# A change to a kernel

A Trainium2 kernel in raw Bass. Each change is traced through the code before it is run; then its result is given, and at the end why.

## The inputs

From the reference program:

~~~python
kernel_name = 'mk_vit_tower_cls_d1_tok_img1024_r4_1972a4'
~~~

The reference program's inputs, by name, type and shape:

~~~text
x: float32 [32, 64, 256, 4]
cls_tok: float32 [1, 1, 256]
L0_tok_Wq_w: float32 [64, 64]
L0_tok_Wq_b: float32 [64]
L0_tok_Wk_w: float32 [64, 64]
L0_tok_Wk_b: float32 [64]
L0_tok_Wv_w: float32 [64, 64]
L0_tok_Wv_b: float32 [64]
L0_tok_w_bias: float32 [256, 256]
L0_tok_out_w: float32 [256, 256]
L0_tok_out_b: float32 [256]
L0_tok_ln_g: float32 [256]
L0_tok_ln_b: float32 [256]
L0_tok_local_mask: bool [256, 256]
L0_attn_Wq: float32 [256, 256]
L0_attn_Wkv: float32 [256, 1280]
L0_attn_Wout: float32 [1024, 256]
L0_ffn_g1: float32 [256]
L0_ffn_Wq: float32 [256, 256]
L0_ffn_Wdkv: float32 [256, 128]
L0_ffn_Wuk: float32 [128, 256]
L0_ffn_Wuv: float32 [128, 256]
L0_ffn_Wo: float32 [256, 256]
L0_ffn_g2: float32 [256]
L0_ffn_gate_w: float32 [256, 8]
L0_ffn_w1: float32 [8, 256, 512]
L0_ffn_w2: float32 [8, 512, 256]
~~~

## The kernel

This version passes the check below. Parts that the changes do not touch are left out, as marked.

~~~python
from contextlib import ExitStack
import numpy as np
import concourse.bass as bass
from concourse import mybir
class Names:
    pass
F32 = mybir.dt.float32
F32R = mybir.dt.float32r
BF16 = mybir.dt.bfloat16
U8 = mybir.dt.uint8
I32 = mybir.dt.int32
U32 = mybir.dt.uint32
# ... lines 13 to 15 left out
P = 128
F, L, H = 64, 256, 4
MODEL = F * H
KT = MODEL // P
LT = L // P
SEQ = L + 1
HEADS, DK, DV = 16, 16, 64
PAIRS = HEADS // 2
GROUPS = HEADS // 4
QCOLS = L + 2
# ... lines 26 to 32 stand in the diff
MASKED = -1e30
CROWS = 80
ROOT_GUESS = 0x5F3759DF
ROOT_STEPS = 12
TINY = 1e-36
def sbuf(nc, ctx, name, shape, dt=F32):
    return ctx.enter_context(nc.sbuf_tensor(name, shape, dt))
# ... lines 40 to 42 left out
def sems(nc, ctx, *names):
    held = [nc.alloc_semaphore(n) for n in names]
    ctx.callback(release, nc, held)
    return held
def power(pool, out, x, exponent):
    e = exponent[0:out.shape[0], :]
    while len(e.shape) < len(out.shape):
        e = e.unsqueeze(len(e.shape))
    return pool.tensor_tensor(out, x, e.to_broadcast(list(out.shape)), ALU.pow)
def load_constants(nc, v, a):
    with ExitStack() as ctx:
# ... lines 54 to 76 left out
        sums = sbuf(nc, ctx, "c_sums", [P, 5, HEADS])
# ... lines 78 to 83 left out
        ps = ctx.enter_context(nc.psum_tensor("ps0", [P, 8, 512], F32))
# ... lines 85 to 93 left out
        def _(sp):
# ... lines 95 to 111 left out
            for hh in range(2):
                rows = slice(hh * F, (hh + 1) * F)
# ... lines 114 to 134 left out
        def _(pool):
# ... lines 136 to 155 left out
            pool.affine_select(out=v.ident[:], in_=v.ident[:], compare_op=ALU.not_equal, fill=1.0, base=0,
                               pattern=[[-1, P]], channel_multiplier=1).then_inc(tables, 1)
# ... lines 158 to 160 left out
            pool.affine_select(out=v.causal_q[:], in_=v.causal_q[:], compare_op=ALU.is_ge, fill=MASKED, base=0,
                               pattern=[[0, 2], [-1, P]], channel_multiplier=1).then_inc(tables, 1)
            pool.affine_select(out=v.causal_k[:], in_=v.causal_k[:], compare_op=ALU.is_ge, fill=MASKED, base=1,
                               pattern=[[-1, 2], [1, P + 1]], channel_multiplier=-1).then_inc(tables, 1)
            pool.affine_select(out=onesel[:], in_=onesel[:], compare_op=ALU.not_equal, fill=1.0, base=-DK,
                               pattern=[[-32, 4]], channel_multiplier=1).then_inc(tables, 1)
            pool.affine_select(out=v.blk4[:], in_=v.blk4[:], compare_op=ALU.is_ge, fill=0.0, base=0,
                               pattern=[[-32, 4]], channel_multiplier=1).then_inc(tables, 1)
            pool.wait_ge(tables, 7)
            pool.affine_select(out=v.blk4[:], in_=v.blk4[:], compare_op=ALU.is_ge, fill=0.0, base=31,
                               pattern=[[32, 4]], channel_multiplier=-1).then_inc(tables, 1)
            pool.wait_ge(tables, 8)
            for r in range(3):
                pool.affine_select(out=mask80[:], in_=mask80[:], compare_op=ALU.not_equal, fill=1.0, base=-32 * r,
                                   pattern=[[-1, HEADS], [0, DV]], channel_multiplier=1).then_inc(tables, 1)
# ... lines 176 to 198 left out
        def _(act):
# ... lines 200 to 214 left out
        def _(dve):
# ... lines 216 to 309 left out
        def _(pe):
# ... lines 311 to 335 left out
def mixer_and_attention(nc, v, a, nb):
    with ExitStack() as ctx:
# ... lines 338 to 351 left out
        xh = sbuf(nc, ctx, "xh", [P, KT, L], F32R)
        xl = sbuf(nc, ctx, "xl", [P, KT, L], F32R)
# ... lines 354 to 377 left out
        R = sbuf(nc, ctx, "R", [P, 2, 2, LT, L])
# ... lines 379 to 394 left out
        ps = ctx.enter_context(nc.psum_tensor("psA", [P, 8, 512], F32))
# ... lines 396 to 406 left out
        (sim_done, relu_done, prob_done, av_done, o_copied, o_sq, o_ss, ss_done, cleared) = sems(
            nc, ctx, "sim_done", "relu_done", "prob_done", "av_done", "o_copied", "o_sq", "o_ss", "ss_done", "cleared")
# ... lines 409 to 419 left out
        VPIECES = ((0, 0, 4), (0, 1, 5), (1, 0, 7), (1, 1, 4))
# ... lines 421 to 1184 left out
def class_tokens(nc, v, a, nb):
    NP = PAIRS * nb
    NT = NP // P
    with ExitStack() as ctx:
# ... lines 1189 to 1196 left out
        on = sbuf(nc, ctx, "b_on", [P, PAIRS, nb])
# ... lines 1198 to 1210 left out
        base = sbuf(nc, ctx, "b_base", [nb, MODEL])
        ps = ctx.enter_context(nc.psum_tensor("psB", [P, 8, 512], F32))
# ... lines 1213 to 1223 left out
        def _(sp):
# ... lines 1225 to 1227 left out
            rows = a.bs[0:nb * SEQ].rearrange("(n s) d -> n s d", s=SEQ)[:, 0, :]
# ... lines 1229 to 1232 left out
        def _(pool):
# ... lines 1234 to 1249 left out
            pool.affine_select(out=v.lower[:], in_=v.lower[:], compare_op=ALU.is_gt, fill=0.0, base=0,
                               pattern=[[1, NEXP], [-1, NEXP]], channel_multiplier=0)
            pool.affine_select(out=v.earlier[:], in_=v.earlier[:], compare_op=ALU.is_gt, fill=0.0, base=0,
                               pattern=[[1, P]], channel_multiplier=-1)
        @block.scalar
        def _(act):
# ... lines 1256 to 1261 left out
        def _(dve):
# ... lines 1263 to 1305 left out
        def _(pe):
# ... lines 1307 to 1341 left out
def latent_attention(nc, v, a, nb):
    with ExitStack() as ctx:
# ... lines 1344 to 1356 left out
        cT = sbuf(nc, ctx, "m_cT", [P, SEQ])
# ... lines 1358 to 1361 left out
        own = sbuf(nc, ctx, "m_own", [P, GROUPS, 4])
        ownp = sbuf(nc, ctx, "m_ownp", [P, GROUPS, 4])
        add = sbuf(nc, ctx, "m_add", [P, 2, LT, 4, DK + 1])
# ... lines 1365 to 1370 left out
        on = sbuf(nc, ctx, "m_on", [P, LT, MODEL])
        oT = sbuf(nc, ctx, "m_oT", [P, KT, L])
        x = sbuf(nc, ctx, "m_x", [P, LT, MODEL])
        base = sbuf(nc, ctx, "m_base", [P, LT, MODEL])
        pad = a.bs.shape[0] - nb * SEQ
        zparts = max(n for n in range(1, P + 1) if pad % n == 0)
        zrow = sbuf(nc, ctx, "m_zrow", [P, pad // zparts * MODEL])
        rsq = sbuf(nc, ctx, "r_sq", [P, LT, MODEL])
        ms = sbuf(nc, ctx, "r_ms", [P, 3, LT])
        tn, idx = v.tn, v.idx
        idle_no = sbuf(nc, ctx, "m_idle_no", [P, 1], I32)
        idle_rows = sbuf(nc, ctx, "m_idle_rows", [P, ROW])
        zT = sbuf(nc, ctx, "r_zT", [P, KT, L])
        lg = sbuf(nc, ctx, "r_lg", [P, LT, NEXP])
        mx = sbuf(nc, ctx, "r_mx", [P, LT])
        gt = sbuf(nc, ctx, "r_gt", [P, LT, NEXP, NEXP])
        eqm = sbuf(nc, ctx, "r_eqm", [P, LT, NEXP, NEXP])
        rank = sbuf(nc, ctx, "r_rank", [P, LT, NEXP])
# ... lines 1389 to 1393 left out
        ex = sbuf(nc, ctx, "r_ex", [P, LT])
        es = sbuf(nc, ctx, "r_es", [P, LT])
# ... lines 1396 to 1398 left out
        ps = ctx.enter_context(nc.psum_tensor("psC", [P, 8, 512], F32))
        w_loaded, idle_row, idle_clear = sems(nc, ctx, "m_w_loaded", "m_idle_row", "m_idle_clear")
        (pad_done, preset, h2_loaded, vl_done, stored, ln_stats, rooted, y_done, kept, hn_done, hn_T, hT_done, lat_done,
         cT_done, k_done, k_copied, v_done, v_copied, q_done, q_copied, kcls_done, pool_step) = sems(
# ... lines 1403 to 1405 left out
        (s_done, max_done, nm_done, qx_done, t_done, own_done, own_exp, exp_done, vl_ready, pv_done, o_copied, back_done,
         rec_done, on_done, on_turned, oT_done, wo_done, x_done, base_done, add_done, ow_done) = sems(
# ... lines 1408 to 1410 left out
        (x_sq, rms, r_rooted, z_done, z_copied, z_turned, zT_done, lg_done, lg_read, rank_step, ranked, chosen, eb_done,
         ex_done, counted, placed, slot_step, gate_step, slots, rows_out) = sems(
# ... lines 1413 to 1434 left out
        def _(sp):
            def load_h2(j, d, loaded):
                need(sp, h2_loaded, loaded)
                sp.dma_start(h2[:, d].rearrange("p t n -> p (t n)"),
                             a.hs[bass.ds(j, 1)].rearrange("n p m -> p (n m)")).then_inc(h2_loaded, 16)
            def results(i, done):
                sp.wait_ge(base_done, done)
                sp.dma_start(bs_rows[bass.ds(i, 1)].rearrange("n (t p) d -> p (n t) d", p=P),
                             base[:]).then_inc(stored, 16)
            def sample(i, d, before, behind):
                at = (i, i + 2, i - 1, 2 * i + 2, 16 * i + 32)
                if not isinstance(i, int):
                    at = [sp.snap(n) for n in at]
                now, two, back, kept_at, h2_at = at
# ... lines 1449 to 1451 left out
                if before:
                    results(back, now)
            def last(i, d):
                results(i, i + 1)
            w1_rows = a.w1.rearrange("e (k p) n -> p (e k) n", p=P)
            w2_rows = a.w2.rearrange("e (m p) d -> p (e m) d", p=P)
            w1_raw = v.w1raw[:].rearrange("p e (k n) -> p (e k) n", k=KT)
            w2_raw = v.w2raw[:].rearrange("p e (m d) -> p (e m) d", m=MT)
            n_parts = NEXP * KT
            turns = (nb - 6) // 2
            def load_weights(n):
                two = 2 * n if isinstance(n, int) else sp.snap(2 * n)
                sp.dma_start(w1_raw[:, bass.ds(n, 1)], w1_rows[:, bass.ds(n, 1)]).then_inc(w_loaded, 16)
                sp.dma_start(w2_raw[:, bass.ds(two, 2)], w2_rows[:, bass.ds(two, 2)]).then_inc(w_loaded, 16)
            sp.wait_ge(pad_done, 1)
            sp.dma_start(a.bs[nb * SEQ:nb * SEQ + pad].rearrange("(p r) d -> p (r d)", p=zparts),
                         zrow[0:zparts, 0:pad // zparts * MODEL]).then_inc(stored, 16)
            load_h2(0, 0, 0)
            load_h2(1, 1, 16)
            sp.wait_ge(idle_row, 2)
            for n in range(v.idle_rows // P):
                r = NEXP * v.rows_e + n * P
                sp.dma_start(v.xg[r:r + P], idle_rows[:]).then_inc(idle_clear, 16)
            for i in range(3):
                sample(i, i % 2, i, 2)
                if turns + i < n_parts:
                    load_weights(turns + i)
            with sp.Fori(0, turns) as n:
                sample(2 * n + 3, 1, 3, 2)
# ... lines 1481 to 1486 left out
            sp.wait_ge(idle_clear, 16 * (v.idle_rows // P))
# ... lines 1488 to 1490 left out
        def _(pool):
# ... lines 1492 to 1494 left out
            def keep(j, d):
                need(pool, base_done, j - 1)
                pool.wait_ge(y_done, LT * j + LT)
                pool.sem_inc(pool_step, 1)
# ... lines 1499 to 1503 left out
            def token_copy(i, e):
                pool.wait_ge(z_done, LT * i)
                pool.sem_inc(pool_step, 1)
                pool.tensor_copy(tn[:, e, 1, :, 0:MODEL], tn[:, e, 0, :, 0:MODEL]).then_inc(z_copied, 1)
                for s in range(2):
                    pool.tensor_copy(tn[:, e, s, :, MODEL + 1],
                                     v.token[:, bass.ds(i - 1, 1)].rearrange("p a t -> p (a t)")).then_inc(z_copied, 1)
            def scatter(i, d, pieces=range(2 * LT)):
                first = isinstance(i, int) and i == 2
                rows = slice(0, nb if first else P)
# ... lines 1514 to 1517 left out
                for n in range(2) if first else pieces:
# ... lines 1519 to 1521 left out
                    pool.sem_inc(pool_step, 1)
                    pool.indirect_dma_start(
                        v.xg, bass.IndirectOffsetOnAxis(ap=idx[rows, d, s, t:t + 1], axis=0),
                        tn[rows, d, s, t], None).then_inc(rows_out, 16)
# ... lines 1526 to 1547 left out
            pool.memset(both[:], 0.0).then_inc(preset, 1)
            pool.memset(vlast[:, :, :, DK:DK + 1], 1.0).then_inc(preset, 1)
            pool.memset(add[:], 0.0).then_inc(preset, 1)
            pool.memset(zrow[:], 0.0).then_inc(pad_done, 1)
            pool.memset(idle_rows[:], 0.0)
            pool.iota(idle_no[:], pattern=[[0, 1]], base=v.out_rows - P, channel_multiplier=1).then_inc(idle_row, 1)
            pool.wait_ge(idle_row, 1)
            pool.tensor_copy(idle_rows[:, MODEL + 1:MODEL + 2], idle_no[:]).then_inc(idle_row, 1)
            roots(0)
            keep(0, 0)
            roots(1)
            samples(pool, sample, last)
            pool.wait_ge(rows_out, sent(nb - 2) + 32)
        @block.scalar
        def _(act):
            def copy_turned(j):
                act.wait_ge(hn_T, j + 1)
                act.activation(hT[:], ps[:, BA, :].rearrange("p (k n) -> p k n", k=KT), ACT.Copy).then_inc(hT_done, 1)
            def copy_latent(j):
                act.wait_ge(lat_done, j + 1)
                act.activation(cT[:, 1:SEQ], ps[:, BA, 0:L], ACT.Copy).then_inc(cT_done, 1)
# ... lines 1569 to 1573 left out
            def copy_queries(j, d, half):
                act.wait_ge(q_done, 2 * j + half + 1)
                act.activation(qT[:, d, 2 * half:2 * half + 2, :],
                               ps[:, BA + half, :].rearrange("p (g n) -> p g n", g=2), ACT.Copy).then_inc(q_copied, 1)
            def copy_values(j, d):
                act.wait_ge(v_done, j + 1)
                act.activation(V[:, d, :, :, 0:DK], ps[:, BA, :].rearrange("p (t h d) -> p t h d", t=LT, d=DK),
                               ACT.Copy).then_inc(v_copied, 1)
            def copy_output(i, g):
                act.wait_ge(pv_done, 4 * i + g + 1)
                act.activation(oa[:, g % 2, :], ps[:, OB + g % 2, 0:L], ACT.Copy).then_inc(o_copied, 1)
            def copy_turned_output(i):
                act.wait_ge(on_turned, i + 1)
                act.activation(oT[:], ps[:, BB, :].rearrange("p (k n) -> p k n", k=KT), ACT.Copy).then_inc(oT_done, 1)
            def powers(i, g):
                act.wait_ge(own_done, 4 * i + g + 1)
                act.activation(ownp[:, g], own[:, g], ACT.Exp).then_inc(own_exp, 1)
# ... lines 1591 to 1658 left out
        def _(dve):
# ... lines 1660 to 1745 left out
            def choose(i):
# ... lines 1747 to 1749 left out
                other = lg[:].unsqueeze(2).to_broadcast([P, LT, NEXP, NEXP])
# ... lines 1751 to 1856 left out
        def _(pe):
# ... lines 1858 to 1934 left out
            def scores(i, d, g, first=None):
# ... lines 1936 to 1948 left out
                for t in (1, 0):
                    cols, keys_t = (slice(0, SEQ), SEQ) if t else (slice(SEQ, SEQ + 1 + P), 1 + P)
                    for h in range(4):
                        rows = slice(32 * h, 32 * h + 32)
# ... lines 1953 to 1968 left out
            def lowered_scores(i, d, g):
                pe.wait_ge(qx_done, 4 * i + g + 1)
                for t in range(LT):
                    for h in range(4):
                        rows = slice(32 * h, 32 * h + 32)
# ... lines 1974 to 2015 left out
            def output(i):
                pe.wait_ge(oT_done, i + 1)
                for t in range(LT):
                    for k in range(KT):
                        last = pe.matmul(ps[:, BB, t * MODEL:(t + 1) * MODEL], oT[:, k, t * P:(t + 1) * P], v.wo[:, k, :],
                                         start=k == 0, stop=k == KT - 1, skip_group_check=True)
                last.then_inc(wo_done, 1)
# ... lines 2023 to 2094 left out
def load_experts(nc, v, a):
    with ExitStack() as ctx:
        n_tab = v.tile_no.shape[1]
        spare = v.w1raw[:].rearrange("p e n -> p (e n)")
        used = 0
        def table(n, *dims, dt=F32):
            nonlocal used
            flat = spare[0:1, used:used + n]
            used += n
            flat = flat if dt is F32 else flat.bitcast(dt)
            return flat.rearrange("p (a b) -> p a b", b=dims[0]) if dims else flat
        rows, tiles, ends, skip = (table(NEXP) for _ in range(4))
# ... lines 2107 to 2120 stand in the diff
        unsent = [(v.last_fill, 2), (v.last_fill, 3)] + [(1 - v.last_fill, n) for n in range(2 * LT)]
        fill = v.fill[0:1, v.last_fill]
        def low_part(eng, n):
            h, l, raw, e = parts[n]
            eng.wait_ge(hi_done, n + 1)
            return eng.tensor_tensor(l[:, e], raw[:, e], h[:, e].bitcast(F32), ALU.subtract)
        @block.sync
        def _(sp):
            sp.wait_ge(misc, 6)
# ... lines 2130 to 2138 stand in the diff
                act.activation(h[:, e], raw[:, e], ACT.Copy).then_inc(hi_done, 1)
        @block.gpsimd
        def _(pool):
            pool.memset(v.zeros[:], 0.0).then_inc(misc, 1)
            pool.iota(last_no[:], pattern=[[0, 1]], base=v.out_rows - P, channel_multiplier=1).then_inc(misc, 1)
            for e in range(NEXP):
                pool.memset(v.region[:, e:e + 1], float(e * v.rows_e))
            pool.iota(v.tile_no[:], pattern=[[1, v.tile_no.shape[1]]], base=0, channel_multiplier=0)
            pool.memset(v.upto[:], 1.0).then_inc(misc, 1)
            pool.memset(v.identd[:], 0.0).then_inc(misc, 1)
            pool.wait_ge(misc, 4)
            pool.tensor_copy(v.zeros[:, MODEL + 1:MODEL + 2], last_no[:]).then_inc(misc, 2)
            pool.affine_select(out=v.upto[:], in_=v.upto[:], compare_op=ALU.is_ge, fill=0.0, base=0,
                               pattern=[[1, NEXP], [-1, NEXP]], channel_multiplier=0).then_inc(misc, 1)
            pool.affine_select(out=v.identd[:], in_=v.identd[:], compare_op=ALU.not_equal, fill=1.0, base=0,
                               pattern=[[-1, P]], channel_multiplier=1)
            for n, (d, piece) in enumerate(unsent):
                t, s = piece // 2, piece % 2
                if n:
                    pool.wait_ge(rows_out, 16 * n)
                pool.sem_inc(out_step, 1)
                pool.indirect_dma_start(v.xg, bass.IndirectOffsetOnAxis(ap=v.idx[:, d, s, t:t + 1], axis=0),
# ... lines 2161 to 2164 left out
        def _(dve):
            dve.tensor_copy(tail[:], fill).then_inc(tails, 1)
            for n in range(spent):
                low_part(dve, n).then_inc(spent_done, 1)
            dve.wait_ge(spent_done, spent)
            dve.wait_ge(misc, 6)
# ... lines 2171 to 2186 stand in the diff
            dve.tensor_tensor(past, b.unsqueeze(2).to_broadcast([1, n_tab, NEXP]),
                              ends.unsqueeze(1).to_broadcast([1, n_tab, NEXP]), ALU.is_ge).then_inc(step, 1)
            dve.wait_ge(step, 9)
            dve.tensor_tensor(moved, past, skip.unsqueeze(1).to_broadcast([1, n_tab, NEXP]),
                              ALU.mult).then_inc(step, 1)
            dve.tensor_reduce(expert, past, AX.X, ALU.add).then_inc(step, 1)
            dve.wait_ge(step, 10)
            dve.tensor_reduce(row, moved, AX.X, ALU.add).then_inc(step, 1)
# ... lines 2195 to 2245 stand in the diff
                load(b, b % XD)
            with sp.Fori(0, (n_tiles - 1) // XD) as i:
                for d in range(XD):
                    sp.wait_ge(x_lo, XD * i + d + 4)
                    load(sp.snap(XD * i + d + XD + 3), (d + 3) % XD)
            n_loads = n_tiles - 1 + XD + 3
            for d in range(XD):
                sp.wait_ge(x_loaded[d], 16 * ((n_loads + XD - 1 - d) // XD))
# ... lines 2254 to 2398 stand in the diff
    v.wvl = sbuf(nc, ctx, "wvl", [P, KT, 1024], F32R)
    v.wkv_bd = sbuf(nc, ctx, "wkv_bd", [P, 2 * P])
    v.wq_bd = sbuf(nc, ctx, "wq_bd", [P, P])
# ... lines 2402 to 2414 left out
def front_stages(nc, v, a, nb, held):
    with ExitStack() as ctx:
# ... lines 2417 to 2448 left out
        v.w1raw, v.w2raw, v.tn, v.idx = [
            held.enter_context(nc.sbuf_tensor(name, shape, dt, side="right"))
            for name, shape, dt in (("w1raw", [P, NEXP, KT * HID], F32), ("w2raw", [P, NEXP, KT * HID], F32),
                                    ("tn", [P, 2, 2, LT, ROW], F32), ("idx", [P, 2, 2, LT], U32))]
        class_tokens(nc, v, a, nb)
        latent_attention(nc, v, a, nb)
def build(nc, a, out):
# ... lines 2456 to 2468 stand in the diff
    v.xg = nc.dram_tensor("xg", (NEXP * v.rows_e + v.idle_rows, ROW), F32, kind="Internal").ap()
    with ExitStack() as ctx:
        v.fill = sbuf(nc, ctx, "fill", [P, 2, NEXP])
        with ExitStack() as held:
            front_stages(nc, v, a, nb, held)
            v.identd = sbuf(nc, ctx, "identd", [P, P])
            v.upto = sbuf(nc, ctx, "upto", [P, NEXP, NEXP])
            v.zeros = sbuf(nc, ctx, "zeros", [P, ROW])
            v.region = sbuf(nc, ctx, "region", [P, NEXP])
# ... lines 2478 to 2484 stand in the diff
        experts(nc, v, out)
def kernel(**inputs):
    import concourse.bacc as bacc
# ... lines 2488 to 2491 left out
    arrays = {
# ... lines 2493 to 2499 left out
        "wqk": np.concatenate([g["L0_attn_Wq"], wk], axis=1), "wv": wv, "wout": g["L0_attn_Wout"],
        "g1": g["L0_ffn_g1"].reshape(1, MODEL), "ffn_wq": g["L0_ffn_Wq"], "wdkv": g["L0_ffn_Wdkv"],
        "wukv": np.concatenate([g["L0_ffn_Wuk"], g["L0_ffn_Wuv"]], axis=1), "wo": g["L0_ffn_Wo"],
        "g2": g["L0_ffn_g2"].reshape(1, MODEL), "gate_w": g["L0_ffn_gate_w"], "w1": g["L0_ffn_w1"],
        "w2": g["L0_ffn_w2"],
    }
    nb = g["x"].shape[0]
    rows = -(-nb * SEQ // CHUNK) * CHUNK
# ... lines 2508 to 2538 left out
    a.w1 = args["w1"]
    a.w2 = args["w2"]
    a.xs = nc.dram_tensor("xs", (rows, MODEL), F32, kind="Internal").ap()
    a.bs = nc.dram_tensor("bs", (rows, MODEL), F32, kind="Internal").ap()
    a.hs = nc.dram_tensor("hs", (nb, P, LT * MODEL), F32, kind="Internal").ap()
    a.vcls_attn = nc.dram_tensor("vcls_attn", (1, HEADS * DV), F32, kind="Internal").ap()
    a.vcls_mla = nc.dram_tensor("vcls_mla", (nb, MODEL), F32, kind="Internal").ap()
    out = nc.dram_tensor("out_rows", (rows, MODEL), F32, kind="ExternalOutput").ap()
    build(nc, a, out)
    r = run(nc, [launched], core_ids=[0])
    return r.results[0]["out_rows"][:nb * SEQ].reshape(nb, SEQ, MODEL)
~~~

## The check

Each version is built for the chip and then run in the instruction-level simulator with its race detector on. The run must end, and the outputs must be finite and agree with the reference within bounds. A version can fail by a data race, a semaphore race, a deadlock, NaN or inf, wrong values, a read of memory that it has not written, or a refusal by the build. The simulator fills memory that was never written with NaN and refuses most reads of bytes that still belong to an earlier tile.

## Change 1, to the kernel above

~~~diff
--- before.py
+++ after.py
@@ -26,7 +26,7 @@
 KCOLS = L + 4
 NEXP, HID = 8, 512
 MT = HID // P
-TOKT, TOKW = 5, 128
+TILE = 2 * P
 CHUNK = 66 * P
 ROW = MODEL + 2
 LN_EPS, RMS_EPS, L2_EPS = 1e-5, 1e-6, 1e-12
@@ -2107,14 +2107,13 @@
         up, tiles_i = (table(NEXP, dt=I32) for _ in range(2))
         sums = table(NEXP * NEXP, NEXP)
         past, moved = (table(n_tab * NEXP, NEXP) for _ in range(2))
-        b, expert, row, free, other, idle_tile, until = (table(n_tab) for _ in range(7))
-        after, pairs_before = (table(n_tab, dt=I32) for _ in range(2))
+        b, expert, row = (table(n_tab) for _ in range(3))
         spent = -(-used // (KT * HID))
         tail = sbuf(nc, ctx, "p_tail", [1, NEXP], I32)
         last_no = sbuf(nc, ctx, "last_no", [P, 1], I32)
         hi_done, spent_done, rows_out, out_step, misc = sems(nc, ctx, "w_hi", "w_spent", "p_rows_out", "p_out_step",
                                                              "d_misc")
-        step, wait_step, tails, cleared = sems(nc, ctx, "p_step", "p_wait_step", "p_tails", "p_cleared")
+        step, tails, cleared = sems(nc, ctx, "p_step", "p_tails", "p_cleared")
         block = ctx.enter_context(nc.Block())
         parts = [(v.w1h, v.w1l, v.w1raw, e) for e in range(NEXP)] + [(v.w2h, v.w2l, v.w2raw, e) for e in range(NEXP)]
         by_pool = (6, 8, 10, 12, 14)
@@ -2130,9 +2129,10 @@
             sp.wait_ge(tails, 1)
             sp.wait_ge(rows_out, 16 * len(unsent))
             for ex in range(NEXP):
-                r = sp.value_load(tail[0:1, ex:ex + 1], min_val=ex * v.rows_e, max_val=(ex + 1) * v.rows_e - P)
-                sp.dma_start(v.xg[bass.ds(r, P)], v.zeros[:]).then_inc(cleared, 16)
-            sp.wait_ge(cleared, 16 * NEXP)
+                r = sp.value_load(tail[0:1, ex:ex + 1], min_val=ex * v.rows_e, max_val=(ex + 1) * v.rows_e - TILE)
+                for h in range(TILE // P):
+                    sp.dma_start(v.xg[bass.ds(sp.snap(r + h * P), P)], v.zeros[:]).then_inc(cleared, 16)
+            sp.wait_ge(cleared, 16 * NEXP * (TILE // P))
         @block.scalar
         def _(act):
             for h, _, raw, e in parts:
@@ -2171,16 +2171,16 @@
             dve.tensor_tensor(rows, fill, v.region[0:1, :], ALU.subtract).then_inc(step, 1)
             dve.tensor_copy(b, v.tile_no[:]).then_inc(step, 1)
             dve.wait_ge(step, 1)
-            dve.tensor_scalar(up, rows, float(P - 1), None, ALU.add).then_inc(step, 1)
+            dve.tensor_scalar(up, rows, float(TILE - 1), None, ALU.add).then_inc(step, 1)
             dve.wait_ge(step, 3)
-            dve.tensor_scalar(tiles_i, up, 7, None, ALU.logical_shift_right).then_inc(step, 1)
+            dve.tensor_scalar(tiles_i, up, 8, None, ALU.logical_shift_right).then_inc(step, 1)
             dve.wait_ge(step, 4)
             dve.tensor_copy(tiles, tiles_i).then_inc(step, 1)
             dve.wait_ge(step, 5)
             dve.wait_ge(misc, 7)
             dve.tensor_tensor(sums, tiles.unsqueeze(1).to_broadcast([1, NEXP, NEXP]), v.upto[0:1],
                               ALU.mult).then_inc(step, 1)
-            dve.tensor_scalar(skip, tiles, -float(P), float(v.rows_e), ALU.mult, ALU.add).then_inc(step, 1)
+            dve.tensor_scalar(skip, tiles, -float(TILE), float(v.rows_e), ALU.mult, ALU.add).then_inc(step, 1)
             dve.wait_ge(step, 6)
             dve.tensor_reduce(ends, sums, AX.X, ALU.add).then_inc(step, 1)
             dve.wait_ge(step, 8)
@@ -2195,51 +2195,45 @@
             dve.wait_ge(step, 11)
             dve.tensor_scalar(v.tile_e[:], expert, float(NEXP - 1), None, ALU.min).then_inc(step, 1)
             dve.wait_ge(step, 12)
-            dve.scalar_tensor_tensor(v.tile_row[:], b, float(P), row, ALU.mult, ALU.add).then_inc(step, 1)
-            dve.tensor_scalar(after, b, 1.0, None, ALU.add).then_inc(wait_step, 1)
-            dve.tensor_tensor(other[:, 1:n_tab], expert[:, 1:n_tab], expert[:, 0:n_tab - 1],
-                              ALU.not_equal).then_inc(wait_step, 1)
-            dve.tensor_scalar(idle_tile, expert, float(NEXP), None, ALU.is_ge).then_inc(wait_step, 1)
-            dve.wait_ge(wait_step, 1)
-            dve.tensor_scalar(pairs_before, after, 1, None, ALU.logical_shift_right).then_inc(wait_step, 1)
-            dve.wait_ge(wait_step, 3)
-            dve.tensor_tensor(other[:, 1:n_tab], other[:, 1:n_tab], idle_tile[:, 1:n_tab], ALU.max).then_inc(wait_step, 1)
-            dve.wait_ge(wait_step, 4)
-            dve.tensor_scalar(free, pairs_before, 16.0, -16.0, ALU.mult, ALU.add).then_inc(wait_step, 1)
-            dve.wait_ge(wait_step, 6)
-            dve.scalar_tensor_tensor(until[:, 1:n_tab], other[:, 1:n_tab], 16.0, free[:, 1:n_tab], ALU.mult,
-                                     ALU.add).then_inc(wait_step, 1)
-            dve.wait_ge(wait_step, 7)
-            dve.tensor_scalar(v.tile_wait[:, 1:n_tab], until[:, 1:n_tab], 16.0, None, ALU.max)
+            dve.scalar_tensor_tensor(v.tile_row[:], b, float(TILE), row, ALU.mult, ALU.add).then_inc(step, 1)
             for n in range(spent, len(parts)):
                 if n not in by_pool:
                     low_part(dve, n)
 def experts(nc, v, out):
     with ExitStack() as ctx:
-        XD = 4
-        x = sbuf(nc, ctx, "e_x", [P, XD, ROW])
-        meta = sbuf(nc, ctx, "e_meta", [P, XD, 2])
-        xh = sbuf(nc, ctx, "e_xh", [P, 2, KT, P], F32R)
-        xl = sbuf(nc, ctx, "e_xl", [P, 2, KT, P], F32R)
-        S = sbuf(nc, ctx, "e_S", [P, 2, HID])
-        sh = sbuf(nc, ctx, "e_sh", [P, 2, MT, P], F32R)
-        sl = sbuf(nc, ctx, "e_sl", [P, 2, MT, P], F32R)
-        y = sbuf(nc, ctx, "e_y", [P, XD, MODEL])
-        dest = sbuf(nc, ctx, "e_dest", [P, XD], U32)
+        XD, HT = 4, TILE // P
+        x = sbuf(nc, ctx, "e_x", [P, XD, HT, ROW])
+        meta = sbuf(nc, ctx, "e_meta", [P, XD, HT, 2])
+        xh = sbuf(nc, ctx, "e_xh", [P, 2, KT, TILE], F32R)
+        xl = sbuf(nc, ctx, "e_xl", [P, 2, KT, TILE], F32R)
+        S = sbuf(nc, ctx, "e_S", [P, 2, MT, TILE])
+        sh = sbuf(nc, ctx, "e_sh", [P, 2, MT, TILE], F32R)
+        sl = sbuf(nc, ctx, "e_sl", [P, 2, MT, TILE], F32R)
+        w1 = sbuf(nc, ctx, "e_w1", [P, 2, 2, KT * HID], F32R)
+        y = sbuf(nc, ctx, "e_y", [P, XD, HT, MODEL])
+        dest = sbuf(nc, ctx, "e_dest", [P, XD, HT], U32)
         ps = ctx.enter_context(nc.psum_tensor("psE", [P, 8, 512], F32))
         x_loaded = sems(nc, ctx, *[f"e_x{d}" for d in range(XD)])
-        x_T, x_hi, x_lo, hid_done, silu_done, s_T, s_hi, s_lo, w2_done, y_done, y_free, y_clear, added0, added1 = sems(
-            nc, ctx, "e_x_T", "e_x_hi", "e_x_lo", "e_hid", "e_silu", "e_s_T", "e_s_hi", "e_s_lo", "e_w2", "e_y",
-            "e_y_free", "e_y_clear", "e_added0", "e_added1")
+        x_T, x_hi, x_lo, hid_done, silu_done, s_hi, s_lo, w2_done, y_done, y_free, y_step, added0, added1, w1_high, w1_low = sems(
+            nc, ctx, "e_x_T", "e_x_hi", "e_x_lo", "e_hid", "e_silu", "e_s_hi", "e_s_lo", "e_w2", "e_y",
+            "e_y_free", "e_y_step", "e_added0", "e_added1", "e_w1_high", "e_w1_low")
         block = ctx.enter_context(nc.Block())
         n_tiles = v.n_tiles
-        top = v.xg.shape[0] - P
-        HB, SB, XB, YB = 0, 2, 4, 6
+        top = v.xg.shape[0] - TILE
+        def registers(eng, name):
+            return [eng.alloc_register(f"expert_{name}{n}") for n in range(XD)]
+        def read_experts(eng, regs, at):
+            eng.load(regs, v.tile_e[0:1, bass.ds(at, XD)])
+        def known(eng, reg):
+            return eng.snap(reg, min_val=0, max_val=NEXP - 1)
+        def part(w, e, c, n):
+            return w[:, bass.ds(e, 1), c:c + n].rearrange("p a n -> p (a n)")
+        HB, XB, YB = 0, 4, 6
         @block.sync
         def _(sp):
             def load(b, d):
                 row = sp.value_load(v.tile_row[0:1, bass.ds(b, 1)], min_val=0, max_val=top)
-                sp.dma_start(x[:, d], v.xg[bass.ds(row, P)]).then_inc(x_loaded[d], 16)
+                sp.dma_start(x[:, d], v.xg[bass.ds(row, TILE)].rearrange("(h p) c -> p h c", p=P)).then_inc(x_loaded[d], 16)
             for b in range(XD + 3):
                 if b >= XD:
                     sp.wait_ge(x_lo, b - XD + 1)
@@ -2254,145 +2248,154 @@
         @block.gpsimd
         def _(pool):
             def add_rows(b, n):
-                added, beside = (added1, added0) if b % 2 else (added0, added1)
+                pool.wait_ge(y_done, HT * n + 1)
                 if b:
-                    until = pool.value_load(v.tile_wait[0:1, bass.ds(n, 1)], min_val=16, max_val=8 * n_tiles + 16)
-                pool.wait_ge(y_done, n + 1)
-                if b >= 2:
-                    pool.wait_ge(added, 8 * (n - b % 2))
+                    pool.wait_ge(added0, 16 * n)
+                    pool.wait_ge(added1, 16 * n)
                     pool.sem_inc(y_free, 1)
-                if b:
-                    pool.wait_ge(beside, until)
-                    pool.sem_inc(y_clear, 1)
-                pool.indirect_dma_start(out, bass.IndirectOffsetOnAxis(ap=dest[:, b % XD:b % XD + 1], axis=0),
-                                        y[:, b % XD], None, compute_op=ALU.add).then_inc(added, 16)
+                for h, added in enumerate((added0, added1)):
+                    if h:
+                        pool.wait_ge(y_done, HT * n + 2)
+                        pool.sem_inc(y_step, 1)
+                    pool.indirect_dma_start(out, bass.IndirectOffsetOnAxis(ap=dest[:, b % XD, h:h + 1], axis=0),
+                                            y[:, b % XD, h], None, compute_op=ALU.add).then_inc(added, 16)
             pool.sem_inc(y_free, XD)
-            turns = (n_tiles - 2) // XD
             add_rows(0, 0)
-            add_rows(1, 1)
-            with pool.Fori(0, turns) as i:
+            with pool.Fori(0, (n_tiles - 1) // XD) as i:
                 for d in range(XD):
-                    add_rows(d + 2, XD * i + d + 2)
-            for b in range(turns * XD + 2, n_tiles):
-                add_rows(b, b)
-            pool.wait_ge(added0, 16 * ((n_tiles + 1) // 2))
-            pool.wait_ge(added1, 16 * (n_tiles // 2))
+                    add_rows(d + 1, XD * i + d + 1)
+            pool.wait_ge(added0, 16 * n_tiles)
+            pool.wait_ge(added1, 16 * n_tiles)
         @block.scalar
         def _(act):
             def x_high(d, n):
                 act.wait_ge(x_T, n)
-                act.activation(xh[:, d].rearrange("p k n -> p (k n)"), ps[:, XB + d, 0:MODEL],
-                               ACT.Copy).then_inc(x_hi, 1)
+                act.activation(xh[:, d].rearrange("p k n -> p (k n)"), ps[:, XB + d, :], ACT.Copy).then_inc(x_hi, 1)
             def silu(d, n):
-                act.wait_ge(hid_done, n)
-                act.activation(S[:, d], ps[:, HB + d, :], ACT.Silu).then_inc(silu_done, 1)
+                for c in range(2):
+                    act.wait_ge(hid_done, 2 * n - 1 + c)
+                    act.activation(S[:, d, 2 * c:2 * c + 2].rearrange("p m n -> p (m n)"), ps[:, HB + 2 * d + c, :],
+                                   ACT.Silu).then_inc(silu_done, 1)
             def s_high(d, n):
-                act.wait_ge(s_T, n)
-                act.activation(sh[:, d].rearrange("p k n -> p (k n)"), ps[:, SB + d, :], ACT.Copy).then_inc(s_hi, 1)
+                act.wait_ge(silu_done, 2 * n)
+                act.activation(sh[:, d], S[:, d], ACT.Copy).then_inc(s_hi, 1)
+            def low_weights(d, e, before):
+                if before is not None:
+                    act.wait_ge(hid_done, before)
+                act.activation(w1[:, d, 1], part(v.w1l, e, 0, KT * HID).bitcast(F32), ACT.Copy).then_inc(w1_low, 1)
+            own = registers(act, "act")
+            read_experts(act, own, 0)
             x_high(0, 1)
+            low_weights(0, known(act, own[0]), None)
             x_high(1, 2)
+            low_weights(1, known(act, own[1]), None)
             silu(0, 1)
             s_high(0, 1)
             x_high(0, 3)
-            with act.Fori(0, (n_tiles - 1) // 2) as i:
-                for d in range(2):
-                    silu(1 - d, 2 * i + d + 2)
-                    s_high(1 - d, 2 * i + d + 2)
-                    x_high(1 - d, 2 * i + d + 4)
+            low_weights(0, known(act, own[2]), 2)
+            with act.Fori(0, (n_tiles - 1) // XD) as i:
+                read_experts(act, own, act.snap(XD * i + 3))
+                es = [known(act, r) for r in own]
+                for d in range(XD):
+                    silu((d + 1) % 2, XD * i + d + 2)
+                    s_high((d + 1) % 2, XD * i + d + 2)
+                    x_high((d + 1) % 2, XD * i + d + 4)
+                    low_weights((d + 1) % 2, es[d], 2 * XD * i + 2 * d + 4)
         @block.vector
         def _(dve):
             def x_low(b, n):
                 d = b % 2
                 dve.wait_ge(x_hi, n)
-                dve.tensor_copy(meta[:, b % XD], x[:, b % XD, MODEL:ROW])
-                dve.tensor_tensor(xl[:, d].rearrange("p k n -> p (k n)"), ps[:, XB + d, 0:MODEL],
+                dve.tensor_copy(meta[:, b % XD], x[:, b % XD, :, MODEL:ROW])
+                dve.tensor_tensor(xl[:, d].rearrange("p k n -> p (k n)"), ps[:, XB + d, :],
                                   xh[:, d].rearrange("p k n -> p (k n)").bitcast(F32), ALU.subtract).then_inc(x_lo, 1)
             def s_low(d, n):
                 dve.wait_ge(s_hi, n)
-                dve.tensor_tensor(sl[:, d].rearrange("p k n -> p (k n)"), ps[:, SB + d, :],
-                                  sh[:, d].rearrange("p k n -> p (k n)").bitcast(F32), ALU.subtract).then_inc(s_lo, 1)
+                dve.tensor_tensor(sl[:, d], S[:, d], sh[:, d].bitcast(F32), ALU.subtract).then_inc(s_lo, 1)
             def take(b, n):
                 d, r = b % 2, b % XD
                 dve.wait_ge(w2_done, n)
                 dve.wait_ge(y_free, n)
-                dve.tensor_copy(dest[:, r:r + 1], meta[:, b % XD, 1:2])
-                dve.tensor_scalar(y[:, r], ps[:, YB + d, 0:MODEL], meta[:, b % XD, 0:1], None,
-                                  ALU.mult).then_inc(y_done, 1)
+                dve.tensor_copy(dest[:, r], meta[:, r, :, 1])
+                for h in range(HT):
+                    dve.tensor_scalar(y[:, r, h], ps[:, YB + d, h * MODEL:(h + 1) * MODEL], meta[:, r, h, 0:1], None,
+                                      ALU.mult).then_inc(y_done, 1)
+            def high_weights(d, e, before):
+                if before is not None:
+                    dve.wait_ge(hid_done, before)
+                dve.tensor_copy(w1[:, d, 0], part(v.w1h, e, 0, KT * HID).bitcast(F32)).then_inc(w1_high, 1)
+            own = registers(dve, "dve")
+            read_experts(dve, own, 0)
             x_low(0, 1)
+            high_weights(0, known(dve, own[0]), None)
             x_low(1, 2)
+            high_weights(1, known(dve, own[1]), None)
             s_low(0, 1)
             x_low(2, 3)
+            high_weights(0, known(dve, own[2]), 2)
             with dve.Fori(0, (n_tiles - 1) // XD) as i:
+                read_experts(dve, own, dve.snap(XD * i + 3))
+                es = [known(dve, r) for r in own]
                 for d in range(XD):
+                    s_low((d + 1) % 2, XD * i + d + 2)
                     take(d, XD * i + d + 1)
-                    s_low((d + 1) % 2, XD * i + d + 2)
+                    dve.wait_ge(y_done, HT * (XD * i + d) + 1)
                     x_low(d + 3, XD * i + d + 4)
+                    high_weights((d + 1) % 2, es[d], 2 * XD * i + 2 * d + 4)
             take(n_tiles - 1, n_tiles)
         @block.tensor
         def _(pe):
-            now = [pe.alloc_register(f"expert_now{n}") for n in range(XD)]
-            ahead = [pe.alloc_register(f"expert_next{n}") for n in range(XD)]
-            def read_experts(regs, at):
-                pe.load(regs, v.tile_e[0:1, bass.ds(at, XD)])
-            def part(w, e, c, n):
-                return w[:, bass.ds(e, 1), c:c + n].rearrange("p a n -> p (a n)")
+            now, ahead = registers(pe, "now"), registers(pe, "next")
             def turn_x(b):
                 for k in range(KT):
-                    last = pe.transpose(ps[:, XB + b % 2, k * P:(k + 1) * P], x[:, b % XD, k * P:(k + 1) * P],
-                                        v.identd[:])
+                    for h in range(HT):
+                        at = k * TILE + h * P
+                        last = pe.transpose(ps[:, XB + b % 2, at:at + P], x[:, b % XD, h, k * P:(k + 1) * P], v.identd[:])
                 last.then_inc(x_T, 1)
-            def hidden(d, e):
-                for k in range(KT):
-                    c = k * HID
-                    pe.matmul(ps[:, HB + d, :], xh[:, d, k], part(v.w1h, e, c, HID), start=k == 0, stop=False)
-                    pe.matmul(ps[:, HB + d, :], xh[:, d, k], part(v.w1l, e, c, HID), start=False, stop=False)
-                    last = pe.matmul(ps[:, HB + d, :], xl[:, d, k], part(v.w1h, e, c, HID), start=False,
-                                     stop=k == KT - 1)
-                last.then_inc(hid_done, 1)
-            def turn_s(d):
+            def hidden(d, n):
+                pe.wait_ge(x_lo, n)
+                pe.wait_ge(w1_high, n)
+                pe.wait_ge(w1_low, n)
                 for m in range(MT):
-                    last = pe.transpose(ps[:, SB + d, m * P:(m + 1) * P], S[:, d, m * P:(m + 1) * P], v.identd[:])
-                last.then_inc(s_T, 1)
+                    rows = ps[:, HB + 2 * d + m // 2, m % 2 * TILE:(m % 2 + 1) * TILE]
+                    for k in range(KT):
+                        c = k * HID + m * P
+                        pe.matmul(rows, w1[:, d, 0, c:c + P], xh[:, d, k], start=k == 0, stop=False)
+                        pe.matmul(rows, w1[:, d, 1, c:c + P], xh[:, d, k], start=False, stop=False)
+                        last = pe.matmul(rows, w1[:, d, 0, c:c + P], xl[:, d, k], start=False, stop=k == KT - 1)
+                    if m % 2:
+                        last.then_inc(hid_done, 1)
             def output(d, e, lows):
-                pe.wait_ge(s_hi, lows)
-                for m in range(MT):
-                    c = m * MODEL
-                    pe.matmul(ps[:, YB + d, 0:MODEL], sh[:, d, m], part(v.w2h, e, c, MODEL), start=m == 0, stop=False)
-                    pe.matmul(ps[:, YB + d, 0:MODEL], sh[:, d, m], part(v.w2l, e, c, MODEL), start=False, stop=False)
                 pe.wait_ge(s_lo, lows)
-                for m in range(MT):
-                    last = pe.matmul(ps[:, YB + d, 0:MODEL], sl[:, d, m], part(v.w2h, e, m * MODEL, MODEL),
-                                     start=False, stop=m == MT - 1)
+                for h in range(HT):
+                    rows = slice(h * P, (h + 1) * P)
+                    sums = ps[:, YB + d, h * MODEL:(h + 1) * MODEL]
+                    for m in range(MT):
+                        c = m * MODEL
+                        pe.matmul(sums, sh[:, d, m, rows], part(v.w2h, e, c, MODEL), start=m == 0, stop=False)
+                        pe.matmul(sums, sh[:, d, m, rows], part(v.w2l, e, c, MODEL), start=False, stop=False)
+                        last = pe.matmul(sums, sl[:, d, m, rows], part(v.w2h, e, c, MODEL), start=False,
+                                         stop=m == MT - 1)
                 last.then_inc(w2_done, 1)
-            def known(reg):
-                return pe.snap(reg, min_val=0, max_val=NEXP - 1)
-            read_experts(now, 0)
+            read_experts(pe, now, 0)
             for b in range(2):
                 pe.wait_ge(x_loaded[b], 16)
                 turn_x(b)
-            pe.wait_ge(x_lo, 1)
-            hidden(0, known(now[0]))
-            pe.wait_ge(silu_done, 1)
-            turn_s(0)
+            hidden(0, 1)
             pe.wait_ge(x_loaded[2], 16)
             turn_x(2)
             with pe.Fori(0, (n_tiles - 1) // XD) as i:
-                es = [known(r) for r in now]
+                es = [known(pe, r) for r in now]
                 for d in range(XD):
-                    pe.wait_ge(x_lo, XD * i + d + 2)
-                    if d == XD - 1:
-                        es.append(known(ahead[0]))
-                    hidden((d + 1) % 2, es[d + 1])
+                    hidden((d + 1) % 2, XD * i + d + 2)
                     if d == XD - 2:
-                        read_experts(ahead, pe.snap(XD * i + XD))
+                        read_experts(pe, ahead, pe.snap(XD * i + XD))
                     output(d % 2, es[d], XD * i + d + 1)
-                    pe.wait_ge(silu_done, XD * i + d + 2)
-                    turn_s((d + 1) % 2)
                     pe.wait_ge(x_loaded[(d + 3) % XD], 16 * i + (16 if d == 0 else 32))
                     turn_x(d + 3)
                 for have, new in zip(now, ahead):
                     pe.reg_mov(have, new)
-            output((n_tiles - 1) % 2, known(now[0]), n_tiles)
+            output((n_tiles - 1) % 2, known(pe, now[0]), n_tiles)
 def first_weights(nc, ctx, v):
     v.wqk = sbuf(nc, ctx, "wqk", [P, KT, 512])
     v.wvh = sbuf(nc, ctx, "wvh", [P, KT, 1024], F32R)
@@ -2456,13 +2459,12 @@
     nb = a.x.shape[0]
     a.bs = out
     v = Names()
-    v.groups = nb * SEQ // (TOKT * P) + 1
     tokens = nb * SEQ
     v.out_rows = out.shape[0]
-    v.rows_e = -(-tokens // P) * P + P
-    v.n_tiles = 2 * v.groups * TOKT + NEXP - 1
+    v.rows_e = -(-tokens // TILE) * TILE + TILE
+    v.n_tiles = -(-((2 * tokens + NEXP * (TILE - 1)) // TILE - 1) // 4) * 4 + 1
     n_tab = v.n_tiles - 1 + 8
-    v.idle_rows = (n_tab - 2 * tokens // P) * P
+    v.idle_rows = (n_tab - 2 * tokens // TILE) * TILE
     v.last_fill = (nb + 1) % 2
     v.kparts = nc.dram_tensor("kparts", (KT, 2, 2, P // 2, L), F32, kind="Internal").ap()
     v.qparts = nc.dram_tensor("qparts", (KT, 2, 3, P // 2, L), F32, kind="Internal").ap()
@@ -2478,7 +2480,6 @@
             v.tile_no = sbuf(nc, ctx, "tile_no", [1, n_tab], I32)
             v.tile_e = sbuf(nc, ctx, "tile_e", [1, n_tab], I32)
             v.tile_row = sbuf(nc, ctx, "tile_row", [1, n_tab], I32)
-            v.tile_wait = sbuf(nc, ctx, "tile_wait", [1, n_tab], I32)
             v.w1h, v.w1l, v.w2h, v.w2l = [sbuf(nc, ctx, n, [P, NEXP, KT * HID], F32R)
                                           for n in ("w1h", "w1l", "w2h", "w2l")]
             load_experts(nc, v, a)
~~~

### Trace

**1. Hunks in order.**
- Constants: `TOKT, TOKW` go, `TILE = 2 * P` = 256 arrives.
- Table hunk: the wait tables and `wait_step` go; `used` and so `spent` shrink.
- Sync tail clear: two 128-row zero writes per expert, with `cleared` raised to match.
- DVE table: add 255, shift by 8, factor 256; the whole `tile_wait` computation goes.
- `experts`: 256-row tiles in two halves, new buffer `w1`, hidden activations kept transposed, PSUM map HB 0-3, XB 4-5, YB 6-7. Semaphores `y_step`, `w1_high`, `w1_low` are new; `s_T`, `y_clear` go.
- `build`: `rows_e`, `n_tiles`, `idle_rows`; `tile_wait` goes.

**2. Sizes.** nb is 32, the first dimension of `x`. With nb = 32, tokens = 8224, out rows = 8448, rows_e = 33·256 + 256 = 8704. Tiles in use are at most floor((16448 + 2040)/256) = 72, and n_tiles = ceil(71/4)·4 + 1 = 73, n_tab = 80. At least 65 tiles are needed for 16448 pairs. idle_rows = (80 − 64)·256 = 4096. The last load is b = 78, whose idle position is at most 78 − 65 = 13, inside 16 idle tiles. For general nb the same formula leaves a row of idle tiles after the last real one, and at least one idle tile (index n_tiles − 1) is always processed, since n_tiles exceeds the bound on real tiles.

**3. Table arithmetic.** `step` runs rows 1, b 2, up 3, tiles_i 4, tiles 5, sums 6, skip 7, ends 8, past 9, moved 10, expert 11, row 12, tile_e 13, tile_row 14. The wait for 12 precedes `tile_row`, which reads `row` (12) and `b` (2). A tile of expert e lands at e·rows_e + 256·(b − tiles before). That is right. used = 32 + 16 + 64 + 1280 + 240 = 1632, so `spent` = 2; `dve.wait_ge(spent_done, spent)` guards the overwrite of raw parts 0 and 1, and each `low_part` has already waited for the ScalarE read through `hi_done`.

**4. Are all rows of a partial tile written?** `tail` = fill; rows c..c+255 get zeros, and the tile ends at most 255 rows past c. The bound c ≤ 8224 ≤ 8704 − 256 holds. The closing line is the loop `for h in range(TILE // P)`, with `cleared` at 16·8·2. Idle rows are written in `range(v.idle_rows // P)`, 32 DMAs, waited for in full.

**5. Space.** `experts`: 8256 + 64 + 4096·2 + 8192·3 + 16384 + 8192 + 32 = 65696 bytes. With 131072 for the split weights and about 3 KiB of tables the total is near 200 KB, more than 5 KiB below the limit of about 208 KiB.

**6. PSUM shapes.** Each XB bank takes k·256 + h·128, up to 512 columns. HB bank 2d + m//2 takes two 256-column groups in sequence; the second `start` clears bits after the first group has ended, and clears no data. YB holds two halves in sequence as well. Operands agree: `w1` columns give 128 hidden units by 256 tokens; `sh[:, d, m, rows]` gives 128 tokens by 256 outputs.

**7. Can the weight slots be overwritten early?** Tile n (from 1) uses slot (n−1)%2. In trip i, d the copies are for n = 4i + d + 4, waiting `hid_done` 2·(4i + d + 2), which is tile n − 2 complete. First: n = 4 waits 4. Last: n = 75 waits 146 = 2·73, which is reached. `es[d]` reads entry 4i + 3 + d, zero-based n − 1. The wait expression closes this.

**8. Hidden path.** `silu(n)` reads bank 2d after count 2n − 1 while PE writes bank 2d + 1: different banks. `hidden(n+2)` follows `output(n)`, which waited `s_lo` n, hence both silu reads. S, sh and sl are reused only after `hid_done` of tile n + 2; TensorE matmuls complete in program order, so `output(n)` has read sh and sl by then.

**9. x path and meta.** `turn_x` for n is issued after `hidden(n−2)`, which waited `x_lo` n − 2, so XB and xh are free. `x_low` of n + 3 writes the meta slot of tile n − 1; the new wait `HT * (XD * i + d) + 1` equals 2(n−1) + 1, past both halves of n − 1. `take(n)` sees meta through w2_done ← x_lo.

**10. YB and deadlock.** `output(n+2)` waits `s_lo` n + 2, issued on DVE after `take(n)`; VectorE is strict FIFO. Walking the prologue: x_low 1, w1 1, hidden 1, silu, s_high, s_low 1, turn_x(2), x_high 3, x_low 3 all find their increments; in trip 0, s_low 2 needs hidden 2, which needs only items already issued, and take 1 follows output 1. `y_free` starts at 4 and reaches 4 + n when tiles 0..n−1 have been added, matching the four slots of `y`.

**11. The adds into `out`.** Pool code for tile n: `pool.wait_ge(added0, 16 * n)` and `added1` likewise, so tiles never overlap. Inside a tile, h = 0 issues its add on `added0`; h = 1 then does only `pool.wait_ge(y_done, HT * n + 2)` and `pool.sem_inc(y_step, 1)` before its own add on `added1`. No line waits for `added0` between them. Can the halves name the same rows of `out`? Real tokens of one expert are distinct. Filler rows are not: `idle_rows[:, MODEL + 1]` holds `out_rows - P + p` for p = 0..127, written identically to every 128-row block, and `v.zeros` carries the same numbers.

**12. Following it to a tile.** Tile n = 72 is idle on any routing. Half 0 names rows out_rows − 128 .. out_rows − 1, and half 1 names exactly those rows. Both are accumulating DMAs, each a read and a later write. The Trainium skill, on DMA: Bandwidth & Descriptors, says that nothing holds the bytes between an accumulate's read and its write, and that the earlier semaphore must be waited for. It also says two DMAs through the same engine or queue are not ordered. A partly filled last tile with at most 127 real rows in the second half overlaps similarly whenever half 0 also has filler, or rows repeat across halves.

**13. Was this guarded before?** The removed code computed `idle_tile` and took `ALU.max` with `other`, so that an idle tile waited for the other queue's add through `until`. The new code serialises tiles but leaves this pair of halves open. The values added are zero and land in pad rows, so the returned slice would stay right; the defect is the missing order, not a wrong number.

**14. Weighing.** Space, indices, weight slots, PSUM banks and waits close. The unordered pair of read-modify-writes on the last 128 rows of `out` occurs on every run, at the idle tile at the latest. The doubt is whether the detector follows the actual rows of an indirect accumulate. The forecast is a data race in DRAM between the two half-tile adds.

Verdict before the run: it fails with a data race (chance of passing: 36 in 100).

### Result

The version failed with a data race.

~~~text
RaceCondition: Single-core race (core 0)
READ(out_rows) without proper synchronization with prior op WRITE(out_rows) that updates e_added0 to 144, but this READ only waited on e_added0 >= 128 since its last clear or decrement (98 increments before that are not counted). Both are SDMA packets (numbered per (queue, engine) ring, over the whole run, in the order their producers registered them): prior is packet #146 on SWDGE queue 0 (qPoolDynamic) engine 7; current is packet #147 on SWDGE queue 0 (qPoolDynamic) engine 7: same ring (engine 7), but no packet from #146 up to (not including) #147 carries DMB, and a bit on the later packet i [cut]
Prior Instruction I-8687 :  PL DMACopy out=[dt.float32@out_rows_set:[[256, 8448], [1, 256]]] in=[dt.float32@e_y_set:[[2048, 128], [1, 256]], dt.uint32@e_dest_set:[[8, 128], [1, 1]], R[Pool_last_index_8685]] queue=qPoolDynamic mode=Copy oob_is_err=True cce_op=AluOpType.add single_packet=False ant_dge_precooked=False  update:S[e_added0]+=16
Current Instruction I-8694 :  PL DMACopy out=[dt.float32@out_rows_set:[[256, 8448], [1, 256]]] in=[dt.float32@e_y_set+256:[[2048, 128], [1, 256]], dt.uint32@e_dest_set+1:[[8, 128], [1, 1]], R[Pool_last_index_8692]] queue=qPoolDynamic mode=Copy oob_is_err=True cce_op=AluOpType.add single_packet=False ant_dge_precooked=False  update:S[e_added1]+=16
~~~

## Trying a fix

Steps 11 and 12 found this fault. For n = 8, the prior add's `e_added0` reaches 144 = 16·9, while the current add, on `e_added1`, follows only the tile-start wait, 16·8 = 128. The second half must wait for `16 * n + 16`. The message is cut.

~~~diff
--- before.py
+++ after.py
@@ -2257,4 +2257,5 @@
                     if h:
                         pool.wait_ge(y_done, HT * n + 2)
+                        pool.wait_ge(added0, 16 * n + 16)
                         pool.sem_inc(y_step, 1)
                     pool.indirect_dma_start(out, bass.IndirectOffsetOnAxis(ap=dest[:, b % XD, h:h + 1], axis=0),
~~~

The wait covers all 16 increments of the first half before the second half's add is issued, and the next tile already waits for both halves, so every pair of adds is ordered. No deadlock arises: the awaited add was issued earlier by Pool and needs nothing later. Space is unchanged, and the end counts stay at 16 · n_tiles. The remaining risk is a later fault that this race hid. Chance of passing: 88 in 100.

The patched version passed the check.

The run confirms that ordering the two halves clears the race and that no deadlock or second fault shows; the patched version was not run on a chip. The patch cures the fault but adds more order than needed: tiles with at least 128 real rows lose the overlap of their halves too. "must wait" is too strong: filler rows that differ between the halves, set at `idle_no` and `last_no`, would also do if `out` had enough pad rows. An idle tile would then need 256 of them to keep the rows within each add distinct too, and at nb = 32 there are 8448 − 8224 = 224.

## Why change 1 failed

The rule of the Trainium skill's DMA page decides: an accumulate must wait for the semaphore of an earlier accumulate on the same bytes, and sharing a ring does not order its read or its write after the earlier write.

On a chip the order is equally absent, but the addends are zeros into pad rows that `[:nb * SEQ]` drops, so the result would stand (not run). Before the change each 128-row tile was one add with distinct filler rows, and `pool.wait_ge(beside, until)` held expert changes and idle tiles apart.

The trace in hindsight. The forecast before the first run was right. Step 11 decided it, and step 12 traced the shared rows.

Step 12's condition for a partly filled tile, that half 0 also has filler, holds and can be said more simply: any real row in the second half means half 0 is full. The overlap needs fewer than 128 real rows in the whole tile.

Step 2 is false in general in "n_tiles exceeds the bound": a bound of 73 gives `n_tiles` 73. At nb = 32 the bound is 72 and the claim holds. That nb is the first dimension of `x`; it fits the 8448 rows printed.

The report at n = 8, with no earlier tile named, likely settles step 14's doubt: the detector follows actual rows. The patched version passed, so the race hid no second fault that the check finds. Step 13 is wrong to say "the other queue's add": `beside` is a semaphore, and the message shows adds on both semaphores on one queue.

To carry over. When a tile is split into several accumulating scatters, list the destination rows of all entries in each piece, filler included, and require either disjoint rows or a wait between the pieces.
